# Attention phase: PSUM bank sharing between projections and the value accumulator, order of the two score matmuls, deferred evacuation, and the diagonal exponentials

A Trainium2 kernel in Tile, reviewed for correctness before it was run.

## The reference

~~~python
import numpy as np
import jax
import jax.numpy as jnp
def _softmax(x, axis=-1):
    return jax.nn.softmax(x, axis=axis)
def _gelu(x):
    return jax.nn.gelu(x, approximate=True)
def _silu(x):
    return jax.nn.silu(x)
def _sigmoid(x):
    return jax.nn.sigmoid(x)
def _layernorm(x, axis=-1, eps=1e-05):
    m = jnp.mean(x, axis=axis, keepdims=True)
    v = jnp.var(x, axis=axis, keepdims=True)
    return (x - m) / jnp.sqrt(v + eps)
def _scatter_add(tgt, idx, src, axis=0):
    return tgt.at[idx].add(src)
def _segment_sum(src, seg, n):
    return jax.ops.segment_sum(src, seg, n)
kernel_name = 'mk_prb_d1_jaxref_r4_515a58'
def setup_inputs(seed: int=0):
    np.random.seed(seed)
    _w = jnp.asarray
    def _L0_attn_setup():
        import jax, jax.numpy as jnp
        import numpy as np
        E2M1_GRID = jnp.array([0.0, 0.5, 1.0, 1.5, 2.0, 3.0, 4.0, 6.0], dtype=jnp.float32)
        E2M1_MIDS = (E2M1_GRID[1:] + E2M1_GRID[:-1]) / 2.0
        FP4_MAX = 6.0
        FP8_E4M3_MAX = 448.0
        def nvfp4_quant_dequant(w):
            O, I = w.shape
            w16 = w.reshape(O, I // 128, 8, 16)
            amax128 = jnp.max(jnp.abs(w16), axis=(-2, -1))
            outer = amax128 / (FP4_MAX * FP8_E4M3_MAX)
            outer = jnp.where(outer > 0, outer, 1.0)
            amax16 = jnp.max(jnp.abs(w16), axis=-1)
            inner = amax16 / FP4_MAX / outer[..., None]
            inner = inner.astype(jnp.float8_e4m3fn).astype(jnp.float32)
            scale = outer[..., None] * inner
            safe = jnp.where(scale > 0, scale, 1.0)[..., None]
            code = w16 / safe
            a = jnp.abs(code)
            idx = jnp.searchsorted(E2M1_MIDS, a)
            q = E2M1_GRID[idx] * jnp.sign(code)
            return (q * scale[..., None]).reshape(O, I)
        key = jax.random.key(seed)
        k0, k1, k2 = jax.random.split(key, 3)
        B, S, H = (2, 512, 512)
        hidden_states = jax.random.normal(k0, (B, S, H), dtype=jnp.float32)
        w_qkv = jax.random.normal(k1, (3 * H, H), dtype=jnp.float32) * 0.023
        w_o = jax.random.normal(k2, (H, H), dtype=jnp.float32) * 0.023
        w_qkv = nvfp4_quant_dequant(w_qkv)
        w_o = nvfp4_quant_dequant(w_o)
        return {'hidden_states': hidden_states, 'w_qkv': w_qkv, 'w_o': w_o}
    _L0_attn_in = _L0_attn_setup()
    def _L0_ffn_setup():
        import jax, jax.numpy as jnp
        import numpy as np
        BLOCK_SIZE = 32
        HIDDEN_SIZE = 512
        MLP_DIM = 4096
        NVFP4_LUT = jnp.array([0.0, 0.5, 1.0, 1.5, 2.0, 3.0, 4.0, 6.0, 0.0, -0.5, -1.0, -1.5, -2.0, -3.0, -4.0, -6.0], dtype=jnp.float32)
        def dequant_nvfp4(W_packed, scales, block=BLOCK_SIZE):
            N = W_packed.shape[0]
            low = W_packed & 15
            high = W_packed >> 4 & 15
            idx = jnp.stack([low, high], axis=-1).reshape(N, -1)
            vals = NVFP4_LUT[idx]
            K = vals.shape[1]
            vals = vals.reshape(N, K // block, block) * scales[:, :, None]
            return vals.reshape(N, K)
        key = jax.random.key(seed)
        ks = jax.random.split(key, 7)
        x = jax.random.normal(ks[0], (4, 32, HIDDEN_SIZE), dtype=jnp.float32)
        gate_W_packed = jax.random.randint(ks[1], (MLP_DIM, HIDDEN_SIZE // 2), 0, 64, dtype=jnp.int32)
        gate_scales = jax.random.uniform(ks[2], (MLP_DIM, HIDDEN_SIZE // BLOCK_SIZE), dtype=jnp.float32) * 0.1 + 0.001
        up_W_packed = jax.random.randint(ks[3], (MLP_DIM, HIDDEN_SIZE // 2), 0, 64, dtype=jnp.int32)
        up_scales = jax.random.uniform(ks[4], (MLP_DIM, HIDDEN_SIZE // BLOCK_SIZE), dtype=jnp.float32) * 0.1 + 0.001
        down_W_packed = jax.random.randint(ks[5], (HIDDEN_SIZE, MLP_DIM // 2), 0, 64, dtype=jnp.int32)
        down_scales = jax.random.uniform(ks[6], (HIDDEN_SIZE, MLP_DIM // BLOCK_SIZE), dtype=jnp.float32) * 0.1 + 0.001
        return {'x': x, 'gate_W_packed': gate_W_packed, 'gate_scales': gate_scales, 'up_W_packed': up_W_packed, 'up_scales': up_scales, 'down_W_packed': down_W_packed, 'down_scales': down_scales}
    _L0_ffn_in = _L0_ffn_setup()
    _d = {'L0_attn_hidden_states': _L0_attn_in['hidden_states'], 'L0_attn_w_qkv': _L0_attn_in['w_qkv'], 'L0_attn_w_o': _L0_attn_in['w_o'], 'L0_ffn_gate_W_packed': _L0_ffn_in['gate_W_packed'], 'L0_ffn_gate_scales': _L0_ffn_in['gate_scales'], 'L0_ffn_up_W_packed': _L0_ffn_in['up_W_packed'], 'L0_ffn_up_scales': _L0_ffn_in['up_scales'], 'L0_ffn_down_W_packed': _L0_ffn_in['down_W_packed'], 'L0_ffn_down_scales': _L0_ffn_in['down_scales']}
    _x0 = _d['L0_attn_hidden_states']
    _d['L0_attn_hidden_states'] = jax.random.normal(jax.random.fold_in(jax.random.key(seed), 1), (1, 2048, 512), dtype=_x0.dtype)
    del _x0
    return _d
def reference(L0_attn_hidden_states, L0_attn_w_qkv, L0_attn_w_o, L0_ffn_gate_W_packed, L0_ffn_gate_scales, L0_ffn_up_W_packed, L0_ffn_up_scales, L0_ffn_down_W_packed, L0_ffn_down_scales):
    def _L0_attn_ref(hidden_states, w_qkv, w_o):
        import jax, jax.numpy as jnp
        import numpy as np
        E2M1_GRID = jnp.array([0.0, 0.5, 1.0, 1.5, 2.0, 3.0, 4.0, 6.0], dtype=jnp.float32)
        E2M1_MIDS = (E2M1_GRID[1:] + E2M1_GRID[:-1]) / 2.0
        FP4_MAX = 6.0
        FP8_E4M3_MAX = 448.0
        def nvfp4_quant_dequant(w):
            O, I = w.shape
            w16 = w.reshape(O, I // 128, 8, 16)
            amax128 = jnp.max(jnp.abs(w16), axis=(-2, -1))
            outer = amax128 / (FP4_MAX * FP8_E4M3_MAX)
            outer = jnp.where(outer > 0, outer, 1.0)
            amax16 = jnp.max(jnp.abs(w16), axis=-1)
            inner = amax16 / FP4_MAX / outer[..., None]
            inner = inner.astype(jnp.float8_e4m3fn).astype(jnp.float32)
            scale = outer[..., None] * inner
            safe = jnp.where(scale > 0, scale, 1.0)[..., None]
            code = w16 / safe
            a = jnp.abs(code)
            idx = jnp.searchsorted(E2M1_MIDS, a)
            q = E2M1_GRID[idx] * jnp.sign(code)
            return (q * scale[..., None]).reshape(O, I)
        B, S, H = hidden_states.shape
        num_heads = 16
        head_dim = H // num_heads
        qkv = jnp.einsum('bsh,oh->bso', hidden_states, w_qkv)
        qkv = qkv.reshape(B, S, 3, num_heads, head_dim)
        qkv = jnp.transpose(qkv, (2, 0, 3, 1, 4))
        q, k, v = (qkv[0], qkv[1], qkv[2])
        scale = 1.0 / jnp.sqrt(jnp.float32(head_dim))
        scores = jnp.einsum('bhqd,bhkd->bhqk', q, k) * scale
        causal = jnp.tril(jnp.ones((S, S), dtype=bool))
        scores = jnp.where(causal, scores, jnp.finfo(scores.dtype).min)
        probs = jax.nn.softmax(scores, axis=-1)
        attn = jnp.einsum('bhqk,bhkd->bhqd', probs, v)
        attn = jnp.transpose(attn, (0, 2, 1, 3)).reshape(B, S, H)
        return jnp.einsum('bsh,oh->bso', attn, w_o)
    def _L0_ffn_ref(x, gate_W_packed, gate_scales, up_W_packed, up_scales, down_W_packed, down_scales):
        import jax, jax.numpy as jnp
        import numpy as np
        BLOCK_SIZE = 32
        HIDDEN_SIZE = 512
        MLP_DIM = 4096
        NVFP4_LUT = jnp.array([0.0, 0.5, 1.0, 1.5, 2.0, 3.0, 4.0, 6.0, 0.0, -0.5, -1.0, -1.5, -2.0, -3.0, -4.0, -6.0], dtype=jnp.float32)
        def dequant_nvfp4(W_packed, scales, block=BLOCK_SIZE):
            N = W_packed.shape[0]
            low = W_packed & 15
            high = W_packed >> 4 & 15
            idx = jnp.stack([low, high], axis=-1).reshape(N, -1)
            vals = NVFP4_LUT[idx]
            K = vals.shape[1]
            vals = vals.reshape(N, K // block, block) * scales[:, :, None]
            return vals.reshape(N, K)
        B, S, H = x.shape
        xt = x.reshape(B * S, H)
        Wg = dequant_nvfp4(gate_W_packed, gate_scales)
        Wu = dequant_nvfp4(up_W_packed, up_scales)
        Wd = dequant_nvfp4(down_W_packed, down_scales)
        gate = jnp.einsum('th,nh->tn', xt, Wg)
        up = jnp.einsum('th,nh->tn', xt, Wu)
        gelu = jnp.tanh(0.7978845608028654 * (gate + 0.044715 * gate ** 3)) * gate * 0.5 + gate * 0.5
        inter = gelu * up
        out = jnp.einsum('tn,hn->th', inter, Wd)
        return out.reshape(B, S, H)
    x = L0_attn_hidden_states
    xn = _layernorm(x, axis=-1)
    x = x + _L0_attn_ref(xn, L0_attn_w_qkv, L0_attn_w_o) + _L0_ffn_ref(xn, L0_ffn_gate_W_packed, L0_ffn_gate_scales, L0_ffn_up_W_packed, L0_ffn_up_scales, L0_ffn_down_W_packed, L0_ffn_down_scales)
    return x
_drawn_inputs = setup_inputs
def setup_inputs(seed=0):
    import zlib
    import numpy as np
    out = dict(_drawn_inputs(seed))
    spreads = {}
    factors = {'L0_attn_w_qkv': 8.0, 'L0_attn_w_o': 8.0}
    for name, (base, spread) in spreads.items():
        noise = np.random.default_rng([zlib.crc32(name.encode()), seed]).standard_normal(out[name].shape)
        drawn = base * np.exp(spread * noise) if base else spread * noise
        out[name] = jnp.asarray(drawn.astype(out[name].dtype))
    for name, factor in factors.items():
        out[name] = (out[name] * factor).astype(out[name].dtype)
    return out
~~~

## The kernel before

This version passed the check below.

~~~python
import math
from contextlib import ExitStack
import concourse.bass as bass
import concourse.tile as tile
from concourse import mybir
from concourse._compat import with_exitstack
from concourse.masks import make_causal_mask, make_identity
F16 = mybir.dt.float16
BF16 = mybir.dt.bfloat16
F32 = mybir.dt.float32
F32R = mybir.dt.float32r
I32 = mybir.dt.int32
AF = mybir.ActivationFunctionType
ALU = mybir.AluOpType
AX = mybir.AxisListType
PSUM = bass.MemoryType.PSUM
P = 128
S = 2048
H = 512
HEADS = 16
D = H // HEADS
NT = S // P
TB = 512
NTB = S // TB
NK = H // P
NOG = H // P
NP = HEADS // 2
FF = 4096
GN = 512
NG = FF // GN
NC = GN // P
EPS = 1e-5
MASKED = -3.0e38
GELU_A = math.sqrt(0.044715)
GELU_B = 0.7978845608028654
SPLIT = 2.0**-12
HIGH = 0xFFFFF000 - (1 << 32)
HIGH_SCALE = (1.0 + SPLIT) / 4.0
MIXED_SCALE = -0.25 / SPLIT
STEPS = NTB * (NTB + 1) * 2
@with_exitstack
def block_kernel(
    ctx: ExitStack,
    tc: tile.TileContext,
    x: bass.AP,
    w_qk: bass.AP,
    w_v: bass.AP,
    w_o: bass.AP,
    packed: bass.AP,
    scales: bass.AP,
    out: bass.AP,
):
    nc = tc.nc
    const = ctx.enter_context(tc.tile_pool(name="const", bufs=1))
    ident = const.tile([P, P], F32, tag="ident", name="ident")
    make_identity(nc, ident)
    mask_qk = const.tile([P, P], F32, tag="mask_qk", name="mask_qk")
    make_causal_mask(nc, mask_qk, mask_val=MASKED)
    ident_h = const.tile([P, P], BF16, tag="ident_h", name="ident_h")
    nc.vector.tensor_copy(ident_h, ident)
    ones_h = const.tile([P, P], BF16, tag="ones_h", name="ones_h")
    nc.vector.memset(ones_h, 1.0)
    ones = const.tile([P, D], F32, tag="ones", name="ones")
    nc.vector.memset(ones, 1.0)
    late = ctx.enter_context(tc.tile_pool(name="late", bufs=1, side="right"))
    aT = [
        [late.tile([P, TB], F32, tag=f"aT{og}_{b}", name=f"aT{og}_{b}") for b in range(NTB)]
        for og in range(NOG)
    ]
    norm_stack = ExitStack()
    norm = norm_stack.enter_context(tc.tile_pool(name="norm", bufs=1, side="right"))
    xnT = [norm.tile([P, NK, TB], F32, tag=f"xnT{b}", name=f"xnT{b}") for b in range(NTB)]
    with (
        tc.manual_schedule(),
        tc.tile_pool(name="small", bufs=4) as small,
        tc.tile_pool(name="wa", bufs=2) as wa,
        tc.tile_pool(name="vals", bufs=1) as vals,
        tc.tile_pool(name="qk", bufs=8) as qkp,
        tc.tile_pool(name="tops", bufs=4) as topsp,
        tc.tile_pool(name="neg", bufs=6) as negp,
        tc.tile_pool(name="probs", bufs=4) as probs,
        tc.tile_pool(name="sums", bufs=5) as sump,
        tc.tile_pool(name="clip", bufs=4) as clipp,
        tc.tile_pool(name="ps_s", bufs=3, space=PSUM) as ps_s,
        tc.tile_pool(name="ps_t", bufs=3, space=PSUM) as ps_t,
        tc.tile_pool(name="ps_1", bufs=1, space=PSUM) as ps_1,
        tc.tile_pool(name="ps_av", bufs=1, space=PSUM) as ps_av,
    ):
        v = [vals.tile([P, 4, H], F32, tag=f"v{b}", name=f"v{b}") for b in range(NTB)]
        parts = [vals.tile([P, 4, P], BF16, tag=f"parts{i}", name=f"parts{i}") for i in range(4)]
        for i in range(4):
            nc.gpsimd.memset(parts[i], 0.0)
        def load_qk(og):
            w = wa.tile([P, NK, 2, P], F32, tag="wqk", name=f"wqk{og}")
            nc.sync.dma_start(out=w, in_=w_qk[og].rearrange("p (k a o) -> p k a o", k=NK, a=2))
            return w
        qT, kT = {}, {}
        def project(og, b, which):
            w = wqk[og]
            ps = ps_1.tile([P, TB], F32, tag="ps1", name=f"ps_qk{og}_{b}_{which}")
            for k in range(NK):
                nc.tensor.matmul(
                    ps,
                    lhsT=w[:, k, which, :],
                    rhs=xnT[b][:, k, :],
                    start=(k == 0),
                    stop=(k == NK - 1),
                )
            t = qkp.tile([P, TB], F32, tag=f"qk{which}", name=f"qk{which}_{og}_{b}")
            (qT, kT)[which][og, b] = t
            if which == 0:
                nc.scalar.activation(t, ps, AF.Copy, scale=1.0 / math.sqrt(D))
            else:
                nc.scalar.copy(t, ps)
        items = [(p, qb) for p in range(NP) for qb in range(NTB)]
        units = []
        for p, qb in items:
            units += [(p, qb, i, c) for i in range(4) for c in range(qb)]
            units += [(p, qb, i, qb) for i in reversed(range(4))]
        steps = [(p, qb, kt) for p, qb in items for kt in range(4 * qb + 4)]
        left = {(p, qb): 4 * (qb + 1) for p, qb in items}
        tops, negs = {}, {}
        def rows_of(p, h):
            j = 2 * (p % 2) + h
            return slice(D * j, D * (j + 1))
        def score_rows(n):
            p, qb, i, c = units[n]
            w = TB if c < qb else (i + 1) * P
            tiles = []
            for h in range(2):
                rows = rows_of(p, h)
                ps = ps_s.tile([P, TB], F32, tag="s", name=f"ps_s{n}_{h}")
                nc.tensor.matmul(
                    ps[:, :w],
                    lhsT=qT[p // 2, qb][rows, i * P : (i + 1) * P],
                    rhs=kT[p // 2, c][rows, :w],
                    start=True,
                    stop=True,
                )
                tiles.append(ps)
            return tiles
        def maxima(n, tiles):
            p, qb, i, c = units[n]
            if (p, qb) not in tops:
                tops[p, qb] = topsp.tile([P, 4, 2, NTB], F32, tag="tops", name=f"tops{p}_{qb}")
            w = TB if c < qb else (i + 1) * P
            for h, ps in enumerate(tiles):
                if c == qb:
                    diag = ps[:, w - P : w]
                    nc.vector.tensor_tensor(diag, diag, mask_qk, ALU.add)
                nc.vector.tensor_reduce(tops[p, qb][:, i, h, c : c + 1], ps[:, :w], AX.X, ALU.max)
            left[p, qb] -= 1
            if left[p, qb] == 0:
                split(n, p, qb)
        due = []
        def split(n, p, qb):
            negm = negp.tile([P, 4, 2], F32, tag="negm", name=f"negm{p}_{qb}")
            nc.vector.tensor_reduce(
                negm, tops[p, qb][:, :, :, : qb + 1], AX.X, ALU.max, negate=True
            )
            buf = parts[2 * (p % 2) + len(negs) % 2]
            part = buf.rearrange("p i (h w) -> p i h w", h=4)[:, :, 2 * (p % 2) : 2 * (p % 2) + 2]
            copy = buf.rearrange("p i (h w) -> p i h w", h=4)[:, :, :2] if p == NP - 1 else None
            for j in range(3):
                nc.gpsimd.tensor_copy(part[:, :, :, j], negm)
                if copy is not None:
                    nc.gpsimd.tensor_copy(copy[:, :, :, j], part[:, :, :, j])
                if j < 2:
                    nc.gpsimd.tensor_tensor(negm, negm, part[:, :, :, j], ALU.subtract)
            due.append((n + 3, p, qb, buf))
        def rows_from_parts():
            _, p, qb, buf = due.pop(0)
            pt = ps_1.tile([P, TB], BF16, tag="ps1", name=f"pm{p}_{qb}")
            for i in range(4):
                nc.tensor.transpose(pt[:, i * P : (i + 1) * P], buf[:, i, :], ident_h)
            negs[p, qb] = negp.tile([P, TB], BF16, tag="neg", name=f"neg{p}_{qb}")
            nc.scalar.copy(negs[p, qb], pt)
        def copy_last():
            for b in range(NTB):
                for t, src in ((qT, qT[NOG - 1, b]), (kT, kT[NOG - 1, b])):
                    which = "01"[t is kT]
                    t[NOG, b] = qkp.tile([P, TB], F32, tag=f"qk{which}", name=f"qk{which}c{b}")
                    nc.sync.dma_start(out=t[NOG, b][:64], in_=src[64:])
        def score_cols(n, other=False):
            p, qb, kt = steps[n]
            c0 = max(0, kt - 4 * qb) * P
            tiles = []
            og, pool = (NOG, ps_s) if other else (p // 2, ps_t)
            for h in range(2):
                rows = rows_of(0 if other else p, h)
                ps = pool.tile([P, TB], F32, tag="s" if other else "t", name=f"ps_t{n}_{h}")
                nc.tensor.matmul(
                    ps[:, c0:],
                    lhsT=kT[og, kt // 4][rows, (kt % 4) * P : (kt % 4 + 1) * P],
                    rhs=qT[og, qb][rows, c0:],
                    start=True,
                    stop=False,
                )
                tiles.append(ps)
            return tiles
        def subtract(n, tiles, other=False):
            p, qb, kt = steps[n]
            c0 = max(0, kt - 4 * qb) * P
            for h, ps in enumerate(tiles):
                first = rows_of(0 if other else p, h).start
                rows = slice(first, first + 3)
                nc.tensor.matmul(
                    ps[:, c0:],
                    lhsT=ones_h[rows, :],
                    rhs=negs[p, qb][rows, c0:],
                    start=False,
                    stop=True,
                )
        def exponentials(n, tiles):
            p, qb, kt = steps[n]
            c0 = max(0, kt - 4 * qb) * P
            prob = probs.tile([P, 2, TB], F32, tag="prob", name=f"prob{n}")
            if kt < 4 * qb:
                for h, ps in enumerate(tiles):
                    nc.scalar.activation(prob[:, h, :], ps, AF.Exp)
                return prob
            for h, ps in enumerate(tiles):
                clip = clipp.tile([P, P], F32, tag="clip", name=f"clip{n}_{h}")
                nc.scalar.activation(clip, ps[:, c0 : c0 + P], AF.Relu, scale=-1.0)
                if c0 + P < TB:
                    nc.scalar.activation(prob[:, h, c0 + P :], ps[:, c0 + P :], AF.Exp)
                nc.scalar.activation(prob[:, h, c0 : c0 + P], clip, AF.Exp, scale=-1.0)
            diag = prob[:, :, c0 : c0 + P]
            nc.gpsimd.affine_select(
                out=diag,
                in_=diag,
                compare_op=ALU.is_ge,
                fill=0.0,
                base=0,
                pattern=[[0, 2], [1, P]],
                channel_multiplier=-1,
            )
            return prob
        avs, sums = {}, {}
        def attend(n, prob):
            p, qb, kt = steps[n]
            if kt == 0:
                avs[p, qb] = ps_av.tile([P, TB], F32, tag="av", name=f"av{p}_{qb}")
            av = avs[p, qb]
            c0 = max(0, kt - 4 * qb) * P
            for h in range(4):
                head = 2 * p + h % 2
                nc.tensor.matmul(
                    av[D * h : D * (h + 1), c0:],
                    lhsT=v[kt // 4][:, kt % 4, D * head : D * (head + 1)] if h < 2 else ones,
                    rhs=prob[:, h % 2, c0:],
                    start=(kt == 0),
                    stop=(kt == 4 * qb + 3),
                )
            if kt == 4 * qb + 3:
                og, half = p // 2, slice(64 * (p % 2), 64 * (p % 2 + 1))
                if p % 2 == 0:
                    sums[og, qb] = sump.tile([P, TB], F32, tag="sums", name=f"sums{og}_{qb}")
                nc.scalar.copy(aT[og][qb][half], av[:64])
                nc.vector.tensor_copy(sums[og, qb][half], av[64:])
                if p % 2 == 1:
                    invert.extend((og, qb, i) for i in range(4))
        invert = []
        def normalize_attention():
            og, qb, i = invert.pop(0)
            part = sums[og, qb][:, i * P : (i + 1) * P]
            nc.vector.reciprocal(part, part)
            dst = aT[og][qb][:, i * P : (i + 1) * P]
            nc.gpsimd.tensor_tensor(dst, dst, part, ALU.mult)
        wqk = {0: None}
        with (
            tc.tile_pool(name="x", bufs=1) as xp,
            tc.tile_pool(name="xn", bufs=2) as xnp,
        ):
            xs = []
            for t in range(NT):
                xt = xp.tile([P, H], F32, tag=f"x{t % 8}", name=f"x{t}")
                nc.sync.dma_start(out=xt, in_=x[t * P : (t + 1) * P, :])
                xs.append(xt)
                if t == 3:
                    wqk[0] = load_qk(0)
                    wv = xp.tile([P, NK, H], F32, tag="wv", name="wv")
                    nc.sync.dma_start(out=wv, in_=w_v.rearrange("p (k o) -> p k o", k=NK))
            wqk[1] = load_qk(1)
            mvs, rstds = {}, {}
            def statistics(b):
                mv = small.tile([P, 4, 2], F32, tag="mv", name=f"mv{b}")
                for i in range(4):
                    st = small.tile([P, 6], F32, tag="st", name=f"st{b}_{i}")
                    nc.vector.bn_stats(st, xs[4 * b + i])
                    nc.vector.bn_aggr(mv[:, i, :], st)
                ve = small.tile([P, 4], F32, tag="ve", name=f"ve{b}")
                nc.vector.tensor_scalar(ve, mv[:, :, 1], EPS, None, ALU.add)
                sd = small.tile([P, 4], F32, tag="sd", name=f"sd{b}")
                nc.scalar.activation(sd, ve, AF.Sqrt)
                q = small.tile([P, 4], F32, tag="q", name=f"q{b}")
                nc.vector.reciprocal(q, sd)
                nc.vector.tensor_tensor(q, q, ve, ALU.mult)
                nc.vector.tensor_tensor(q, q, sd, ALU.add)
                nc.vector.tensor_scalar(q, q, 0.5, None, ALU.mult)
                rstd = small.tile([P, 4], F32, tag="rstd", name=f"rstd{b}")
                nc.vector.reciprocal(rstd, q)
                mvs[b], rstds[b] = mv, rstd
            def normalize(b, i):
                xn = xnp.tile([P, NK, 8, 16], F32, tag="xn", name=f"xn{b}_{i}")
                nc.vector.tensor_scalar(
                    xn,
                    xs[4 * b + i].rearrange("p (b r k) -> p k r b", b=16, r=8),
                    mvs[b][:, i, 0:1],
                    rstds[b][:, i : i + 1],
                    ALU.subtract,
                    ALU.mult,
                )
                pt = ps_t.tile([P, TB], F32, tag="t", name=f"ptx{b}_{i}")
                for k in range(NK):
                    nc.tensor.transpose(
                        pt[:, k * P : (k + 1) * P], xn[:, k].rearrange("p r b -> p (r b)"), ident
                    )
                nc.scalar.copy(
                    xnT[b][:, :, i * P : (i + 1) * P],
                    pt.rearrange("p (k t) -> p k t", k=NK),
                )
            def project_values(t):
                ps = ps_av.tile([P, H], F32, tag="av", name=f"ps_v{t}")
                for k in range(NK):
                    nc.tensor.matmul(
                        ps,
                        lhsT=xnT[t // 4][:, k, (t % 4) * P : (t % 4 + 1) * P],
                        rhs=wv[:, k, :],
                        start=(k == 0),
                        stop=(k == NK - 1),
                    )
                nc.scalar.copy(v[t // 4][:, t % 4, :], ps)
            statistics(0)
            for i in range(4):
                normalize(0, i)
            done = 0
            for b in range(NTB):
                if b + 1 < NTB:
                    statistics(b + 1)
                project(0, b, 0)
                if b + 1 < NTB:
                    normalize(b + 1, 0)
                project(0, b, 1)
                for i in range(4):
                    if i > 0 and b + 1 < NTB:
                        normalize(b + 1, i)
                    for n in range(done, done + b + 1):
                        if due and n >= due[0][0]:
                            rows_from_parts()
                        ps = score_rows(n)
                        if n == done:
                            project_values(4 * b + i)
                        maxima(n, ps)
                    done += b + 1
        pending = []
        last = len(steps) - STEPS
        for n, (p, qb, kt) in enumerate(steps[:last]):
            og, own = p // 2, n % (2 * STEPS)
            if due and n + STEPS >= due[0][0]:
                rows_from_parts()
            ps = score_cols(n)
            ps_max = score_rows(n + STEPS)
            subtract(n, ps)
            if len(pending) == 2:
                attend(*pending.pop(0))
            prob = exponentials(n, ps)
            maxima(n + STEPS, ps_max)
            pending.append((n, prob))
            if invert and kt < 4 * qb:
                normalize_attention()
            if og + 1 < NOG and own % 4 == 0 and 4 <= own <= 32:
                project(og + 1, own // 8 if own % 8 else own // 8 - 1, (own // 4) % 2)
            if own == 36 and og + 2 < NOG:
                wqk[og + 2] = load_qk(og + 2)
            if n == last - STEPS:
                copy_last()
        while due:
            rows_from_parts()
        for n in range(last, len(steps), 2):
            two = [score_cols(n), score_cols(n + 1, other=True)]
            subtract(n, two[0])
            subtract(n + 1, two[1], other=True)
            for _ in range(2):
                attend(*pending.pop(0))
            for i in range(2):
                pending.append((n + i, exponentials(n + i, two[i])))
            if invert:
                normalize_attention()
        while pending:
            attend(*pending.pop(0))
        while invert:
            normalize_attention()
    lmp = ctx.enter_context(tc.tile_pool(name="lm", bufs=1, reuse_waits="tile"))
    accp = ctx.enter_context(tc.tile_pool(name="acc", bufs=1, reuse_waits="tile"))
    wdp = ctx.enter_context(tc.tile_pool(name="wd", bufs=2, reuse_waits="tile"))
    stage = ctx.enter_context(tc.tile_pool(name="stage", bufs=3, reuse_waits="tile"))
    tp = ctx.enter_context(tc.tile_pool(name="deq", bufs=2, reuse_waits="tile"))
    gup = ctx.enter_context(tc.tile_pool(name="gu", bufs=4, reuse_waits="tile"))
    ps_f = ctx.enter_context(tc.tile_pool(name="ps_f", bufs=8, space=PSUM))
    def bank(name):
        return ps_f.tile([P, TB], F32, tag="f", name=name)
    W = 2 * P
    def load_words(g, m, j):
        words = packed[g].rearrange("p (m c n) -> p m c n", m=3, c=2)[:, m]
        scale = scales[g].rearrange("b (m n) -> b m n", m=3)[:, m]
        pk = stage.tile([P, W], I32, tag="pk", name=f"pk{g}_{m}_{j}")
        if m < 2:
            cols = slice(j * P, (j + 1) * P)
            nc.sync.dma_start(out=pk.rearrange("p (c n) -> p c n", c=2), in_=words[:, :, cols])
        else:
            cols = slice((j % 2) * W, (j % 2 + 1) * W)
            nc.sync.dma_start(out=pk, in_=words[:, j // 2, cols])
        n = cols.stop - cols.start
        sc = stage.tile([P, W], F32, tag="sc", name=f"sc{g}_{m}_{j}")
        for r in range(8):
            nc.sync.dma_start(out=sc[16 * r : 16 * (r + 1), :n], in_=scale[:, cols])
        return pk, sc
    gu, wd = {}, {}
    def piece(g, m, j, staged):
        key = f"{g}_{m}_{j}"
        pk, sc = staged
        code = tp.tile([P, W], I32, tag="code", name=f"code{key}")
        nc.vector.tensor_scalar(code, pk, 0xFF, None, ALU.bitwise_and)
        yield 0.29
        spread = tp.tile([P, W], I32, tag="spread", name=f"spread{key}")
        nc.vector.scalar_tensor_tensor(
            spread, code, 12, code, ALU.logical_shift_left, ALU.bitwise_or
        )
        yield 0.43
        y = tp.tile([P, W], I32, tag="code", name=f"y{key}")
        nc.vector.tensor_scalar(
            y, spread, 9, 0x0E000E00, ALU.logical_shift_left, ALU.bitwise_and
        )
        yield 0.29
        nc.vector.tensor_scalar(y, y, 0x40004000, None, ALU.bitwise_or)
        yield 0.29
        nc.vector.tensor_scalar(
            spread, spread, 12, 0x80008000 - (1 << 32), ALU.logical_shift_left, ALU.bitwise_and
        )
        yield 0.29
        y16 = y.bitcast(F16)
        mag = tp.tile([P, W], I32, tag="mag", name=f"mag{key}")
        mag16 = mag.bitcast(F16)
        nc.vector.tensor_scalar(mag16, y16, 4.0, -4.0, ALU.min, ALU.add)
        yield 0.29
        nc.vector.tensor_tensor(mag16, mag16, y16, ALU.add)
        yield 0.43
        nc.vector.tensor_tensor(mag, mag, spread, ALU.bitwise_or)
        if m == 2:
            cols = slice((j % 2) * W, (j % 2 + 1) * W)
            for nib in range(2):
                c = 2 * (j // 2) + nib
                if (g, c) not in wd:
                    wd[g, c] = wdp.tile([P, H], F32, tag=f"wd{nib}", name=f"wd{g}_{c}")
                codes = mag16.rearrange("p (n nib) -> p nib n", nib=2)[:, nib]
                nc.gpsimd.tensor_tensor(wd[g, c][:, cols], codes, sc, ALU.mult)
            yield 0.43
            return
        w = tp.tile([P, NK, P], F32, tag="w", name=f"w{key}")
        for c in range(2):
            nc.gpsimd.tensor_tensor(
                w[:, 2 * c : 2 * c + 2],
                mag16.rearrange("p (c n nib) -> p c nib n", c=2, nib=2)[:, c],
                sc[:, :P].unsqueeze(1).to_broadcast([P, 2, P]),
                ALU.mult,
            )
        yield 0.43
        yield None
        parts = gup.tile([P, 3, NK, P], F32R, tag="gu", name=f"gu{key}")
        high = tp.tile([P, NK, P], F32, tag="high", name=f"high{key}")
        nc.vector.tensor_scalar(high.bitcast(I32), w.bitcast(I32), HIGH, None, ALU.bitwise_and)
        nc.gpsimd.tensor_tensor(parts[:, 1], w, high, ALU.subtract)
        nc.scalar.activation(parts[:, 2], high, AF.Copy, scale=SPLIT)
        nc.scalar.copy(parts[:, 0], high)
        nc.gpsimd.tensor_tensor(
            parts[:, 2], parts[:, 2].bitcast(F32), parts[:, 1].bitcast(F32), ALU.subtract
        )
        gu[g, m, j] = parts
        yield 0.43
    pieces = [(0, 0, 0), (0, 1, 0), (0, 2, 0)]
    for g in range(NG):
        for j in range(0, NC, 2):
            pieces += [(g, 0, j + 1), (g, 1, j + 1), (g, 2, j + 1)]
            h, i = (g, j + 2) if j + 2 < NC else (g + 1, 0)
            if h < NG:
                pieces += [(h, 0, i), (h, 1, i), (h, 2, i)]
    staged = []
    def fetch():
        if pieces:
            staged.append((pieces[0], load_words(*pieces.pop(0))))
    def weights():
        rest, made = None, 0
        while True:
            if made < limit[0]:
                key, words = staged.pop(0)
                ops = piece(*key, words)
                for i, cost in enumerate(ops):
                    if cost is None:
                        break
                    yield cost
                    if i == 3 and rest is not None:
                        yield from rest
                        rest = None
                fetch()
                made += 1
                if key[1] < 2:
                    rest = ops
            else:
                if rest is not None:
                    yield from rest
                    rest = None
                yield None
    work = weights()
    budget, limit = [0.0], [3]
    def advance(us):
        budget[0] = min(budget[0] + us, us + 0.3)
        while budget[0] > 0:
            cost = next(work)
            if cost is None:
                return
            budget[0] -= cost
    def need(made):
        while not made():
            assert next(work) is not None
    lm = [lmp.tile([P, 2, NK, TB], F32R, tag=f"lm{b}", name=f"lm{b}") for b in range(NTB)]
    xh = {}
    def end(rest):
        if rest is not None:
            for _ in rest:
                pass
    def token_rest(b, k):
        x, low, mixed = xnT[b][:, k], lm[b][:, 0, k], lm[b][:, 1, k]
        high = tp.tile([P, TB], F32, tag="high", name=f"highx{b}_{k}")
        nc.vector.tensor_scalar(high.bitcast(I32), x.bitcast(I32), HIGH, None, ALU.bitwise_and)
        nc.gpsimd.tensor_tensor(low, x, high, ALU.subtract)
        yield
        nc.vector.scalar_tensor_tensor(
            mixed, high, SPLIT, low.bitcast(F32), ALU.mult, ALU.subtract
        )
        nc.scalar.activation(low, low.bitcast(F32), AF.Copy, scale=1.0 / SPLIT)
    def token_high(b, k):
        xh[b, k] = late.tile([P, TB], F32R, tag=f"aT{k}_{b}", name=f"xh{b}_{k}")
        nc.vector.scalar_tensor_tensor(
            xh[b, k], lm[b][:, 0, k].bitcast(F32), -SPLIT, xnT[b][:, k], ALU.mult, ALU.add
        )
    with tc.manual_schedule():
        wo = []
        for og in range(0, NOG, 2):
            t = gup.tile([P, 3, NK, P], F32, tag="gu", name=f"wo{og}")
            for i in range(2):
                wo.append(t[:, i].rearrange("p k o -> p (k o)"))
                nc.sync.dma_start(out=wo[og + i], in_=w_o[og + i])
        acc = [accp.tile([P, H], F32, tag=f"acc{t}", name=f"acc{t}") for t in range(NT)]
        for t in range(NT):
            nc.sync.dma_start(out=acc[t], in_=x[t * P : (t + 1) * P, :])
            if t in (1, 2, 3):
                fetch()
        tokens = None
        for t in range(NT):
            po = bank(f"po{t}")
            for og in range(NOG):
                nc.tensor.matmul(
                    po,
                    lhsT=aT[og][t // 4][:, (t % 4) * P : (t % 4 + 1) * P],
                    rhs=wo[og],
                    start=(og == 0),
                    stop=(og == NOG - 1),
                )
            nc.vector.tensor_tensor(acc[t], acc[t], po, ALU.add)
            end(tokens)
            tokens = token_rest(t // 4, t % 4)
            next(tokens)
            if t >= 4:
                token_high(t // 4 - 1, t % 4)
            if t >= 3:
                advance(0.9)
        need(lambda: (0, 0, 0) in gu and (0, 1, 0) in gu)
        end(tokens)
        for k in range(NK):
            token_high(NTB - 1, k)
        norm_stack.close()
        ip = ctx.enter_context(
            tc.tile_pool(name="inter", bufs=10, side="right", reuse_waits="tile")
        )
        ep = ctx.enter_context(tc.tile_pool(name="elem", bufs=2, side="right", reuse_waits="tile"))
        def combine(ps, dst, name):
            t = ep.tile([P, TB], F32, tag="t", name=f"t{name}")
            nc.scalar.activation(t, ps[0], AF.Copy, scale=HIGH_SCALE)
            nc.vector.scalar_tensor_tensor(dst, ps[1], MIXED_SCALE, t, ALU.mult, ALU.add)
        def products(g, m, j, b):
            ps = [bank(f"gu{g}_{m}_{j}_{b}_{i}") for i in range(2)]
            parts = gu[g, m, j]
            for k in range(NK):
                for dst, i, mov, start, stop in (
                    (ps[0], 0, xh[b, k], k == 0, False),
                    (ps[0], 1, lm[b][:, 0, k], False, k == NK - 1),
                    (ps[1], 2, lm[b][:, 1, k], k == 0, k == NK - 1),
                ):
                    nc.tensor.matmul(dst, lhsT=parts[:, i, k], rhs=mov, start=start, stop=stop)
            return ps
        inters = {}
        def gate_and_up(g, j, b):
            name = f"{g}_{j}_{b}"
            need(lambda: (g, 0, j) in gu and (g, 1, j) in gu)
            ps = products(g, 0, j, b)
            down()
            gate = ep.tile([P, TB], F32, tag="gate", name=f"gate{name}")
            combine(ps, gate, f"g{name}")
            e = ep.tile([P, TB], F32, tag="e", name=f"e{name}")
            nc.scalar.activation(e, gate, AF.Square, scale=GELU_A)
            advance(0.5)
            nc.vector.scalar_tensor_tensor(e, e, 1.0, gate, ALU.add, ALU.mult)
            nc.scalar.activation(e, e, AF.Tanh, scale=GELU_B)
            add()
            ps = products(g, 1, j, b)
            down()
            nc.vector.scalar_tensor_tensor(gate, e, 1.0, gate, ALU.add, ALU.mult)
            advance(0.8)
            inter = ip.tile([P, TB], F32, tag="inter", name=f"inter{name}")
            combine(ps, inter, f"u{name}")
            nc.vector.scalar_tensor_tensor(inter, gate, 0.5, inter, ALU.mult, ALU.mult)
            inters[g, j, b] = inter
            if j % 2 == 1:
                downs.extend((g, j, 4 * b + i) for i in range(4))
            add()
            advance(1.4)
        downs, adds = [], []
        def down():
            if not downs:
                return
            g, j, t = downs.pop(0)
            po = bank(f"pd{g}_{j}_{t}")
            for c in (j - 1, j):
                nc.tensor.matmul(
                    po,
                    lhsT=inters[g, c, t // 4][:, (t % 4) * P : (t % 4 + 1) * P],
                    rhs=wd[g, c],
                    start=(c == j - 1),
                    stop=(c == j),
                )
            adds.append((g, j, t, po))
        def add():
            if not adds:
                return
            g, j, t, po = adds.pop(0)
            nc.vector.scalar_tensor_tensor(acc[t], po, 0.25, acc[t], ALU.mult, ALU.add)
            if (g, j) == (NG - 1, NC - 1):
                nc.sync.dma_start(out=out[t * P : (t + 1) * P, :], in_=acc[t])
        for g in range(NG):
            for j in range(NC):
                for b in range(NTB):
                    limit[0] = min(3 * (NC * g + j + 2), 3 * NC * NG)
                    gate_and_up(g, j, b)
        while downs:
            down()
            add()
def _arranged(a):
    import numpy as np
    x = np.asarray(a["L0_attn_hidden_states"]).reshape(S, H)
    w = np.asarray(a["L0_attn_w_qkv"])
    w_qk = w[: 2 * H].reshape(2, NOG, P, 16, 8, 4)
    w_qk = w_qk.transpose(1, 4, 3, 5, 0, 2).reshape(NOG, P, NK * 2 * P)
    w_v = w[2 * H :].reshape(H, 16, 8, 4).transpose(2, 1, 3, 0).reshape(P, NK * H)
    w_o = np.asarray(a["L0_attn_w_o"]).T.reshape(NOG, P, H)
    def wide(w):
        w = np.asarray(w).reshape(NG, 16, 8, 4, 16, 8, 2)
        return w.transpose(0, 5, 4, 6, 3, 2, 1).reshape(NG, P, 2 * GN)
    def wide_scales(s):
        return np.asarray(s).reshape(NG, 16, 8, 4, 16).transpose(0, 4, 3, 2, 1).reshape(NG, 16, GN)
    wd = np.asarray(a["L0_ffn_down_W_packed"]).reshape(H, NG, 16, 8, 2)
    wd = wd.transpose(1, 3, 2, 4, 0).reshape(NG, P, 2 * H)
    sd = np.asarray(a["L0_ffn_down_scales"]).reshape(H, NG, 16).transpose(1, 2, 0)
    packed = np.concatenate(
        [wide(a["L0_ffn_gate_W_packed"]), wide(a["L0_ffn_up_W_packed"]), wd], axis=2
    )
    scales = np.concatenate(
        [wide_scales(a["L0_ffn_gate_scales"]), wide_scales(a["L0_ffn_up_scales"]), sd], axis=2
    )
    named = {
        "x": x, "w_qk": w_qk, "w_v": w_v, "w_o": w_o, "packed": packed, "scales": scales
    }
    return {n: np.ascontiguousarray(v) for n, v in named.items()}
def kernel(**inputs):
    import concourse.bacc as bacc
    from concourse.bass_utils import run_bass_kernel_spmd
    arrays = _arranged(inputs)
    nc = bacc.Bacc("TRN2", target_bir_lowering=False, num_devices=1, dynamic_dma_scratch_size=1024)
    args = [
        nc.dram_tensor(n, v.shape, mybir.dt.from_np(v.dtype), kind="ExternalInput").ap()
        for n, v in arrays.items()
    ]
    out = nc.dram_tensor("out", (S, H), F32, kind="ExternalOutput").ap()
    with tile.TileContext(nc) as tc:
        block_kernel(tc, *args, out)
    r = run_bass_kernel_spmd(nc, [arrays], core_ids=[0])
    return r.results[0]["out"].reshape(1, S, H)
~~~

## The change

The two single-bank PSUM pools become one pool of two banks. Attention accumulators alternate between the banks by item, and projections and transposed maxima take whichever bank the current accumulator does not hold. The finished accumulator is copied out one trip later, so PE can start the next item without waiting for the copy. The small negated-maximum matmul now opens each score group and the key-query matmul closes it. The diagonal block gets a single Exp per head, and `affine_select` zeroes the masked half afterwards.

~~~diff
--- before.py
+++ after.py
@@ -79,14 +79,16 @@
         tc.tile_pool(name="tops", bufs=4) as topsp,
         tc.tile_pool(name="neg", bufs=6) as negp,
         tc.tile_pool(name="probs", bufs=4) as probs,
         tc.tile_pool(name="sums", bufs=5) as sump,
-        tc.tile_pool(name="clip", bufs=4) as clipp,
         tc.tile_pool(name="ps_s", bufs=3, space=PSUM) as ps_s,
         tc.tile_pool(name="ps_t", bufs=3, space=PSUM) as ps_t,
-        tc.tile_pool(name="ps_1", bufs=1, space=PSUM) as ps_1,
-        tc.tile_pool(name="ps_av", bufs=1, space=PSUM) as ps_av,
+        tc.tile_pool(name="ps_m", bufs=1, space=PSUM) as ps_m,
     ):
+        turn = [0]
+        def spare(dtype, name):
+            i = (turn[0] + 1) % 2
+            return ps_m.tile([P, TB], dtype, tag=f"m{i}", name=name)
         v = [vals.tile([P, 4, H], F32, tag=f"v{b}", name=f"v{b}") for b in range(NTB)]
         parts = [vals.tile([P, 4, P], BF16, tag=f"parts{i}", name=f"parts{i}") for i in range(4)]
         for i in range(4):
             nc.gpsimd.memset(parts[i], 0.0)
@@ -96,9 +98,9 @@
             return w
         qT, kT = {}, {}
         def project(og, b, which):
             w = wqk[og]
-            ps = ps_1.tile([P, TB], F32, tag="ps1", name=f"ps_qk{og}_{b}_{which}")
+            ps = spare(F32, f"ps_qk{og}_{b}_{which}")
             for k in range(NK):
                 nc.tensor.matmul(
                     ps,
                     lhsT=w[:, k, which, :],
@@ -169,9 +171,9 @@
                     nc.gpsimd.tensor_tensor(negm, negm, part[:, :, :, j], ALU.subtract)
             due.append((n + 3, p, qb, buf))
         def rows_from_parts():
             _, p, qb, buf = due.pop(0)
-            pt = ps_1.tile([P, TB], BF16, tag="ps1", name=f"pm{p}_{qb}")
+            pt = spare(BF16, f"pm{p}_{qb}")
             for i in range(4):
                 nc.tensor.transpose(pt[:, i * P : (i + 1) * P], buf[:, i, :], ident_h)
             negs[p, qb] = negp.tile([P, TB], BF16, tag="neg", name=f"neg{p}_{qb}")
             nc.scalar.copy(negs[p, qb], pt)
@@ -184,64 +186,59 @@
         def score_cols(n, other=False):
             p, qb, kt = steps[n]
             c0 = max(0, kt - 4 * qb) * P
             tiles = []
-            og, pool = (NOG, ps_s) if other else (p // 2, ps_t)
+            pool = ps_s if other else ps_t
             for h in range(2):
+                first = rows_of(0 if other else p, h).start
+                rows = slice(first, first + 3)
+                ps = pool.tile([P, TB], F32, tag="s" if other else "t", name=f"ps_t{n}_{h}")
+                nc.tensor.matmul(
+                    ps[:, c0:],
+                    lhsT=ones_h[rows, :],
+                    rhs=negs[p, qb][rows, c0:],
+                    start=True,
+                    stop=False,
+                )
+                tiles.append(ps)
+            return tiles
+        def add_scores(n, tiles, other=False):
+            p, qb, kt = steps[n]
+            c0 = max(0, kt - 4 * qb) * P
+            og = NOG if other else p // 2
+            for h, ps in enumerate(tiles):
                 rows = rows_of(0 if other else p, h)
-                ps = pool.tile([P, TB], F32, tag="s" if other else "t", name=f"ps_t{n}_{h}")
                 nc.tensor.matmul(
                     ps[:, c0:],
                     lhsT=kT[og, kt // 4][rows, (kt % 4) * P : (kt % 4 + 1) * P],
                     rhs=qT[og, qb][rows, c0:],
-                    start=True,
-                    stop=False,
-                )
-                tiles.append(ps)
-            return tiles
-        def subtract(n, tiles, other=False):
-            p, qb, kt = steps[n]
-            c0 = max(0, kt - 4 * qb) * P
-            for h, ps in enumerate(tiles):
-                first = rows_of(0 if other else p, h).start
-                rows = slice(first, first + 3)
-                nc.tensor.matmul(
-                    ps[:, c0:],
-                    lhsT=ones_h[rows, :],
-                    rhs=negs[p, qb][rows, c0:],
                     start=False,
                     stop=True,
                 )
         def exponentials(n, tiles):
             p, qb, kt = steps[n]
             c0 = max(0, kt - 4 * qb) * P
             prob = probs.tile([P, 2, TB], F32, tag="prob", name=f"prob{n}")
-            if kt < 4 * qb:
-                for h, ps in enumerate(tiles):
-                    nc.scalar.activation(prob[:, h, :], ps, AF.Exp)
-                return prob
             for h, ps in enumerate(tiles):
-                clip = clipp.tile([P, P], F32, tag="clip", name=f"clip{n}_{h}")
-                nc.scalar.activation(clip, ps[:, c0 : c0 + P], AF.Relu, scale=-1.0)
-                if c0 + P < TB:
-                    nc.scalar.activation(prob[:, h, c0 + P :], ps[:, c0 + P :], AF.Exp)
-                nc.scalar.activation(prob[:, h, c0 : c0 + P], clip, AF.Exp, scale=-1.0)
-            diag = prob[:, :, c0 : c0 + P]
-            nc.gpsimd.affine_select(
-                out=diag,
-                in_=diag,
-                compare_op=ALU.is_ge,
-                fill=0.0,
-                base=0,
-                pattern=[[0, 2], [1, P]],
-                channel_multiplier=-1,
-            )
+                nc.scalar.activation(prob[:, h, c0:], ps[:, c0:], AF.Exp)
+            if kt >= 4 * qb:
+                diag = prob[:, :, c0 : c0 + P]
+                nc.gpsimd.affine_select(
+                    out=diag,
+                    in_=diag,
+                    compare_op=ALU.is_ge,
+                    fill=0.0,
+                    base=0,
+                    pattern=[[0, 2], [1, P]],
+                    channel_multiplier=-1,
+                )
             return prob
         avs, sums = {}, {}
         def attend(n, prob):
             p, qb, kt = steps[n]
             if kt == 0:
-                avs[p, qb] = ps_av.tile([P, TB], F32, tag="av", name=f"av{p}_{qb}")
+                turn[0] = (NTB * p + qb) % 2
+                avs[p, qb] = ps_m.tile([P, TB], F32, tag=f"m{turn[0]}", name=f"av{p}_{qb}")
             av = avs[p, qb]
             c0 = max(0, kt - 4 * qb) * P
             for h in range(4):
                 head = 2 * p + h % 2
@@ -252,16 +249,20 @@
                     start=(kt == 0),
                     stop=(kt == 4 * qb + 3),
                 )
             if kt == 4 * qb + 3:
-                og, half = p // 2, slice(64 * (p % 2), 64 * (p % 2 + 1))
-                if p % 2 == 0:
-                    sums[og, qb] = sump.tile([P, TB], F32, tag="sums", name=f"sums{og}_{qb}")
-                nc.scalar.copy(aT[og][qb][half], av[:64])
-                nc.vector.tensor_copy(sums[og, qb][half], av[64:])
-                if p % 2 == 1:
-                    invert.extend((og, qb, i) for i in range(4))
-        invert = []
+                full.append((p, qb))
+        full, invert = [], []
+        def keep_attention():
+            p, qb = full.pop(0)
+            av = avs[p, qb]
+            og, half = p // 2, slice(64 * (p % 2), 64 * (p % 2 + 1))
+            if p % 2 == 0:
+                sums[og, qb] = sump.tile([P, TB], F32, tag="sums", name=f"sums{og}_{qb}")
+            nc.scalar.copy(aT[og][qb][half], av[:64])
+            nc.vector.tensor_copy(sums[og, qb][half], av[64:])
+            if p % 2 == 1:
+                invert.extend((og, qb, i) for i in range(4))
         def normalize_attention():
             og, qb, i = invert.pop(0)
             part = sums[og, qb][:, i * P : (i + 1) * P]
             nc.vector.reciprocal(part, part)
@@ -320,9 +321,9 @@
                     xnT[b][:, :, i * P : (i + 1) * P],
                     pt.rearrange("p (k t) -> p k t", k=NK),
                 )
             def project_values(t):
-                ps = ps_av.tile([P, H], F32, tag="av", name=f"ps_v{t}")
+                ps = ps_m.tile([P, H], F32, tag="m0", name=f"ps_v{t}")
                 for k in range(NK):
                     nc.tensor.matmul(
                         ps,
                         lhsT=xnT[t // 4][:, k, (t % 4) * P : (t % 4 + 1) * P],
@@ -352,21 +353,24 @@
                         if n == done:
                             project_values(4 * b + i)
                         maxima(n, ps)
                     done += b + 1
-        pending = []
+        pending, waiting = [], False
         last = len(steps) - STEPS
         for n, (p, qb, kt) in enumerate(steps[:last]):
             og, own = p // 2, n % (2 * STEPS)
             if due and n + STEPS >= due[0][0]:
                 rows_from_parts()
             ps = score_cols(n)
             ps_max = score_rows(n + STEPS)
-            subtract(n, ps)
+            add_scores(n, ps)
             if len(pending) == 2:
                 attend(*pending.pop(0))
             prob = exponentials(n, ps)
             maxima(n + STEPS, ps_max)
+            if waiting:
+                keep_attention()
+            waiting = bool(full)
             pending.append((n, prob))
             if invert and kt < 4 * qb:
                 normalize_attention()
             if og + 1 < NOG and own % 4 == 0 and 4 <= own <= 32:
@@ -378,18 +382,23 @@
         while due:
             rows_from_parts()
         for n in range(last, len(steps), 2):
             two = [score_cols(n), score_cols(n + 1, other=True)]
-            subtract(n, two[0])
-            subtract(n + 1, two[1], other=True)
+            add_scores(n, two[0])
+            add_scores(n + 1, two[1], other=True)
             for _ in range(2):
                 attend(*pending.pop(0))
             for i in range(2):
                 pending.append((n + i, exponentials(n + i, two[i])))
+            if waiting:
+                keep_attention()
+            waiting = bool(full)
             if invert:
                 normalize_attention()
         while pending:
             attend(*pending.pop(0))
+        while full:
+            keep_attention()
         while invert:
             normalize_attention()
     lmp = ctx.enter_context(tc.tile_pool(name="lm", bufs=1, reuse_waits="tile"))
     accp = ctx.enter_context(tc.tile_pool(name="acc", bufs=1, reuse_waits="tile"))
~~~

## The check

The check is the build for the chip, then a run in the instruction-level simulator with its race detector on. The run must end, and the outputs must be finite and agree with the reference within bounds. The ways it can end:

A. it passes
B. a data race: two accesses to the same memory (SBUF, PSUM or DRAM) that nothing orders, a PSUM bank conflict among them
C. a semaphore race: a wait that different increments can meet, or an increment or clear that is not ordered with a wait and can change what the wait sees
D. deadlock or hang: instructions wait on each other for ever, whether the build finds the cycle, the simulator stops, or the run times out
E. NaN or inf turns up in an output or on the way
F. wrong values: finite, but they differ from the reference by more than the check allows
G. a read of memory that was never written or still holds another tile's data, or an access out of bounds
H. the build refuses the kernel: no space, an operand or instruction that the hardware rules do not allow, or a check of the builder such as low-precision accumulation
I. the chip stops the program with an error

## The review, before the run

**Bank count.** `ps_s` 3 + `ps_t` 3 + `ps_m` with tags `m0` and `m1` at `bufs=1` makes 8 banks, as before. Mixing BF16 and F32 tiles in one tag was already done in `ps1`.

**Alternation of `m0` and `m1` (deadlock, overwritten data).** `turn[0] = (NTB * p + qb) % 2` flips on every consecutive item, since NTB is 4. The danger is a `spare` tile taking the old accumulator's bank before `keep_attention`.
- Let the last `kt` be attended on trip n. `full` is appended and `waiting` becomes True at the end of n.
- On trip n+1, `rows_from_parts` runs first, with the old `turn`, so it takes the other bank.
- `attend` with `kt == 0` then switches `turn`, and `keep_attention` follows in the same trip. Only `exponentials` and `maxima` lie between, and neither calls `spare`.
- `project` comes after the keep. At n=5 (0,0) fills, at n=6 (0,1) opens `m1` and (0,0) is kept, and at n=8 `project` takes `m0`.
- The `project` at n=4 used `m1`, and its ACT copy was issued before (0,1) opens there.

Every earlier user of a slot has its last access earlier in program order, so no wait cycle appears.

**First phase.** `turn` is 0, so `project` and `rows_from_parts` use `m1` and `project_values` uses `m0`. Accumulator (0,0) opens `m0` after `project_values(15)` has been copied.

**Paired tail.** Each item has a multiple of 4 steps, so a pair never holds both an end and a start. (6,3) is in `m1` and (7,0) in `m0`. The `while due` drain before the tail uses `m0`, whose (6,2) was kept long before. (7,3) is collected by `while full`.

**Sums and normalisation.** `sums` has 5 slots. At `keep_attention` for (p+1,0) only `sums[og,3]` may still be live. All four of (og,0) are finished by `kt=1` of (p,2). `invert` is extended only after the odd half has been copied.

**Score group.** The bf16 matmul has `start=True, stop=False` over `ps[:, c0:]`. The F32 one has `start=False, stop=True` over the same columns and partitions. The Trainium skill, "PSUM — Partial Sum Buffer", says the second then adds where the first set the bits. Other PE work between them goes to other banks. `negs[p, qb]` is produced at the head of an earlier trip. The largest difference from the old order is fp32 rounding.

**Evacuation.** ACT reads `av[:64]` and DVE reads `av[64:]`, which are different quadrants. The next accumulator is in the other bank.

**Select.** `affine_select` covers exactly `c0:c0+P`, and `attend` reads only from `c0`. No unwritten column of `prob` is read.

**Least trusted place: `nc.scalar.activation(prob[:, h, c0:], ps[:, c0:], AF.Exp)` on the diagonal.** The old Relu pair limited masked arguments to at most 0. Now a masked score is exponentiated relative to a maximum taken over allowed keys only.
- Weights have deviation 0.023·8 = 0.184, so q and k elements have about 4.16 and scores about 17.3.
- In later tiles the maximum covers at least 128 keys, and the argument stays far below 88.7.
- In tile 0, query row 0 has only its own key. The best of 127 masked scores is near 2.6·17.3 = 45, minus its own score of deviation 17.3.
- Passing 88.7 needs about 2.3 deviations. That is about 1 % per head, or about 2 % once the spread of the query's length is counted.
- Over 16 heads, plus a little for rows 1 and 2, the chance is about 0.3.

If it overflows, infinity is written to `prob` before the select removes it. The output would probably stay right, because the select substitutes the fill, but a check for non-finite intermediate values would stop the run. If no row overflows, values up to e^88 are discarded without effect.

**Space and names.** SBUF use only falls with the clip pool gone. No use of `clipp`, `ps_1` or `ps_av` remains.

Chances: A 63 %, B 2 %, C 1 %, D 3 %, E 25 %, F 2 %, G 2 %, H 1 %, I 1 %.

Forecast: A

## The result

The version produced NaN or inf.

~~~text
NonfiniteError: dt.float32@ps_t0_0_894_set:[[512, 128], [1, 512]]_acted has 96 nonfinite elements, 0.146484375%
~~~

## The repair

A later version passed the same check. Against the failing version:

~~~diff
--- before.py
+++ after.py
@@ -54,8 +54,9 @@
     const = ctx.enter_context(tc.tile_pool(name="const", bufs=1))
     ident = const.tile([P, P], F32, tag="ident", name="ident")
     make_identity(nc, ident)
-    mask_qk = const.tile([P, P], F32, tag="mask_qk", name="mask_qk")
-    make_causal_mask(nc, mask_qk, mask_val=MASKED)
+    mask_qk = const.tile([P, TB], F32, tag="mask_qk", name="mask_qk")
+    nc.vector.memset(mask_qk[:, : TB - P], 0.0)
+    make_causal_mask(nc, mask_qk[:, TB - P :], mask_val=MASKED)
     ident_h = const.tile([P, P], BF16, tag="ident_h", name="ident_h")
     nc.vector.tensor_copy(ident_h, ident)
     ones_h = const.tile([P, P], BF16, tag="ones_h", name="ones_h")
@@ -80,6 +81,7 @@
         tc.tile_pool(name="neg", bufs=6) as negp,
         tc.tile_pool(name="probs", bufs=4) as probs,
         tc.tile_pool(name="sums", bufs=5) as sump,
+        tc.tile_pool(name="clip", bufs=2) as clipp,
         tc.tile_pool(name="ps_s", bufs=3, space=PSUM) as ps_s,
         tc.tile_pool(name="ps_t", bufs=3, space=PSUM) as ps_t,
         tc.tile_pool(name="ps_m", bufs=1, space=PSUM) as ps_m,
@@ -147,10 +149,14 @@
                 tops[p, qb] = topsp.tile([P, 4, 2, NTB], F32, tag="tops", name=f"tops{p}_{qb}")
             w = TB if c < qb else (i + 1) * P
             for h, ps in enumerate(tiles):
+                top = tops[p, qb][:, i, h, c : c + 1]
                 if c == qb:
-                    diag = ps[:, w - P : w]
-                    nc.vector.tensor_tensor(diag, diag, mask_qk, ALU.add)
-                nc.vector.tensor_reduce(tops[p, qb][:, i, h, c : c + 1], ps[:, :w], AX.X, ALU.max)
+                    nc.vector.tensor_tensor_reduce(
+                        ps[:, :w], ps[:, :w], mask_qk[:, TB - w :], 1.0, MASKED,
+                        ALU.add, ALU.max, top,
+                    )
+                else:
+                    nc.vector.tensor_reduce(top, ps[:, :w], AX.X, ALU.max)
             left[p, qb] -= 1
             if left[p, qb] == 0:
                 split(n, p, qb)
@@ -218,19 +224,26 @@
             p, qb, kt = steps[n]
             c0 = max(0, kt - 4 * qb) * P
             prob = probs.tile([P, 2, TB], F32, tag="prob", name=f"prob{n}")
+            if kt < 4 * qb:
+                for h, ps in enumerate(tiles):
+                    nc.scalar.activation(prob[:, h, :], ps, AF.Exp)
+                return prob
+            clip = clipp.tile([P, 2, P], F32, tag="clip", name=f"clip{n}")
             for h, ps in enumerate(tiles):
-                nc.scalar.activation(prob[:, h, c0:], ps[:, c0:], AF.Exp)
-            if kt >= 4 * qb:
-                diag = prob[:, :, c0 : c0 + P]
-                nc.gpsimd.affine_select(
-                    out=diag,
-                    in_=diag,
-                    compare_op=ALU.is_ge,
-                    fill=0.0,
-                    base=0,
-                    pattern=[[0, 2], [1, P]],
-                    channel_multiplier=-1,
-                )
+                nc.scalar.activation(clip[:, h], ps[:, c0 : c0 + P], AF.Relu, scale=-1.0)
+                if c0 + P < TB:
+                    nc.scalar.activation(prob[:, h, c0 + P :], ps[:, c0 + P :], AF.Exp)
+            diag = prob[:, :, c0 : c0 + P]
+            nc.scalar.activation(diag, clip, AF.Exp, scale=-1.0)
+            nc.gpsimd.affine_select(
+                out=diag,
+                in_=diag,
+                compare_op=ALU.is_ge,
+                fill=0.0,
+                base=0,
+                pattern=[[0, 2], [1, P]],
+                channel_multiplier=-1,
+            )
             return prob
         avs, sums = {}, {}
         def attend(n, prob):
~~~

## Which parts matter

Each of these was run through the same check:

- only the part of the repair at lines 57 to 58 (from `mask_qk = const.tile([P, P], F32, tag="mask_qk", name="mask_qk")`) of the failing version: was refused by the build ("AssertionError: tensor_tensor free size mismatch: AP[0] has 128 elements per partition, AP[2] has 512 elements per partition /   line 705, in kernel: block_kernel(tc, *args, out) /   line 356, in block_kernel: maxima(n, ps)")
- only the part of the repair at lines 83 to 83 (from `tc.tile_pool(name="ps_s", bufs=3, space=PSUM) as ps_s,`) of the failing version: produced NaN or inf, as before
- only the part of the repair at lines 150 to 153 (from `if c == qb:`) of the failing version: was refused by the build ("AssertionError: custom_op TENSOR_TENSOR_REDUCE_ADD_MAX: free size mismatch: AP[0] has 512 elements per partition, AP[2] has 128 elements per partition /   line 708, in kernel: block_kernel(tc, *args, out) /   line 359, in block_kernel: maxima(n, ps)")
- the repair without its part at lines 57 to 58 (from `mask_qk = const.tile([P, P], F32, tag="mask_qk", name="mask_qk")`) of the failing version: was refused by the build ("AssertionError: custom_op TENSOR_TENSOR_REDUCE_ADD_MAX: free size mismatch: AP[0] has 512 elements per partition, AP[2] has 128 elements per partition /   line 716, in kernel: block_kernel(tc, *args, out) /   line 367, in block_kernel: maxima(n, ps)")
- the repair without its part at lines 150 to 153 (from `if c == qb:`) of the failing version: was refused by the build ("AssertionError: tensor_tensor free size mismatch: AP[0] has 128 elements per partition, AP[2] has 512 elements per partition /   line 713, in kernel: block_kernel(tc, *args, out) /   line 364, in block_kernel: maxima(n, ps)")
- the repair without its part at lines 221 to 233 (from `for h, ps in enumerate(tiles):`) of the failing version: produced NaN or inf, as before

## Why

**The fault.** `nc.scalar.activation(prob[:, h, c0:], ps[:, c0:], AF.Exp)` in `exponentials` also runs on the diagonal block. There, just under half the entries are keys later than the query. `affine_select` zeroes them only afterwards.

The subtracted maximum does not cover those keys. `maxima` adds `mask_qk` to the diagonal before reducing, so `negs` holds the negated maximum over allowed keys only. An allowed score minus that maximum is at most about 0. A masked score has no upper limit, and `Exp` overflows fp32 above about 88.7.

**The message.** `ps_t0_0` is `name=f"ps_t{n}_{h}"` with n=0 and h=0. `steps[0]` is p=0, qb=0, kt=0, so `c0` is 0 and the pattern `[[512, 128], [1, 512]]` is the whole tile. 96 of 65,536 elements is 0.146484375 %. The only activation that reads this tile is the `Exp`, so `_acted` is taken to be its result.

In this tile query 0 has one allowed key, query 1 has two, and so on, so the first columns have low maxima and many masked keys. The run stopped at the first step of the main loop, on its first head.

**What removes it.** The repair restores the branch on `kt < 4 * qb` and, on the diagonal, the pair `AF.Relu, scale=-1.0` then `AF.Exp, scale=-1.0`. This computes exp(min(x, 0)), so the argument is never positive. Allowed entries are unchanged except for rounding above 0. It removes the overflow itself and does not merely hide it from the check. The `clip` pool is needed only to hold the intermediate.

**What the partial runs decide.** The repair without its `exponentials` part has the wide mask, the fused `tensor_tensor_reduce` and the `clip` pool, and it produced NaN or inf as before. Those parts therefore do not cure the fault. The pool alone also failed as before. The wide mask and the fused reduce depend on each other: each without the other was refused by the build for a free-size mismatch. They rework how the maxima are computed.

The `exponentials` part together with the pool, and nothing else, was not run. The version before the change had the same Relu and Exp pair with the narrow mask and passed, which supports that those two parts suffice.

The new order of the score matmuls, the shared `m0` and `m1` banks and the deferred `keep_attention` are all in the repaired version, which passed. They are not the cause. The repaired version still exponentiates the unmasked columns directly, so the bad elements lay in the diagonal block.

**What is not settled.** The count is far above what independent inputs give. With score deviation 17.3, a difference of two scores has deviation 24.5, and column 0 would hold about 127 × 0.00015 ≈ 0.02 overflows, not 96.

The reference offers a candidate reason. `x` is drawn from `fold_in(jax.random.key(seed), 1)` and `w_qkv` from `k1`, the second key of `split(key, 3)` on the same seed. In some JAX configurations these would be the same key, and for t below 1536 row t of `x` could then match row t of `w_qkv` before quantisation, up to the factor 0.023.

For t below 32, a query of head 0 would then have one element near 0.184 × 512 ≈ 94. Its scores would have deviation near 94 × 4.16 / 5.66 ≈ 69, and tens of overflows would be expected. No run shows whether the keys coincide. The mechanism does not depend on it.

Whether the failing version's final output would have been right was not run.

## On a chip

Probably little harm, because `affine_select` with `fill=0.0` replaces the overflowed entries before `attend` reads them, provided it selects and does not multiply. This rests on the code alone; nothing shown says what the chip's `Exp` returns for an argument that overflows fp32.

## The review in hindsight

The review named the right line, the right tile and the right mechanism, then chose A. The step that most likely went wrong is the estimate: "so q and k elements have about 4.16 and scores about 17.3", ending in "the chance is about 0.3". It assumed that `x` and `w_qkv` are independent and says nothing of how `setup_inputs` makes their keys. `fold_in(jax.random.key(seed), 1)` beside `split(key, 3)` on the same seed was a reason to doubt it.

The review was right that a select afterwards would not save the run: "a check for non-finite intermediate values would stop the run". Case E as worded, "in an output or on the way", says that such values count.

The code gave a structural warning too. The version that passed spent a Relu activation and a `clip` tile per head to hold the diagonal argument at or below 0. With nothing left in the code to bound that argument, passing depended wholly on the drawn data.

Its clearing of the bank alternation, the score group and the deferred copy is borne out, since the repaired version keeps all three and passes.

## What to carry to other kernels

When a change drops a clamp or mask in front of an exponential and leaves the masking to a later select, ask what bounds the argument of the entries that will be thrown away. A maximum taken over allowed entries bounds only those, and the first causal tile, where a row may have a single allowed key, is a likely worst case. A later select does not help if every intermediate is checked for non-finite values. If only an estimate of the data's spread stands between the code and an overflow, treat the bound as missing.
